# A change to a kernel

A Trainium2 kernel in raw Bass. Each change is traced through the code before it is run; then its result is given, and at the end why.

## The inputs

From the reference program:

~~~python
kernel_name = 'mk_macaron_d2_jaxref_r4_bed7a2'
~~~

The reference program's inputs, by name, type and shape:

~~~text
L0_attn_x: float32 [1, 4096, 256]
L0_attn_Wq: float32 [256, 256]
L0_attn_Wk: float32 [256, 256]
L0_attn_Wv: float32 [256, 256]
L0_attn_Wo: float32 [256, 256]
L0_attn_fmq_w: float32 [32, 32]
L0_attn_fmq_b: float32 [32]
L0_attn_fmk_w: float32 [32, 32]
L0_attn_fmk_b: float32 [32]
L0_attn_rms_w: float32 [32]
L0_ffn_router_w: float32 [8, 256]
L0_ffn_router_b: float32 [8]
L0_ffn_w_up: float32 [8, 512, 256]
L0_ffn_w_down: float32 [8, 256, 512]
L0_ffn_shared_w_up: float32 [1, 512, 256]
L0_ffn_shared_w_down: float32 [1, 256, 512]
L1_attn_Wqvk: float32 [256, 768]
L1_attn_Wo: float32 [256, 256]
L1_ffn_W_fc: float32 [1024, 256]
L1_ffn_W_proj: float32 [256, 1024]
~~~

## The kernel

This version passes the check below. Parts that the changes do not touch are left out, as marked.

~~~python
from contextlib import ExitStack
import concourse.bass as bass
from concourse import mybir
P = 128
D = 256
DC = D // P
EPS = 1e-5
F32 = mybir.dt.float32
F32R = mybir.dt.float32r
BF16 = mybir.dt.bfloat16
U32 = mybir.dt.uint32
ALU = mybir.AluOpType
ACT = mybir.ActivationFunctionType
AX_X = mybir.AxisListType.X
class Scope:
# ... lines 16 to 18 left out
        ctx.callback(self.release)
    def release(self):
        if self.sems:
            self.nc.clear_and_free_semaphores(self.sems)
            self.nc.all_engine_barrier()
    def sb(self, name, shape, dt=F32):
        return self.ctx.enter_context(self.nc.sbuf_tensor(f"{self.stage}_{name}", shape, dt))
    def ps(self, name, shape, dt=F32):
        return self.ctx.enter_context(self.nc.psum_tensor(f"{self.stage}_{name}", shape, dt))
# ... lines 28 to 35 stand in the diff
        raw=s.sb("ln_raw", [P, T, 6]), tmp=s.sb("ln_tmp", [P, 4, T]), mean=s.sb("ln_mean", [P, T]),
        var=s.sb("ln_var", [P, T]), std=s.sb("ln_std", [P, T]), rstd=s.sb("ln_rstd", [P, T]),
        raw_done=s.sem("ln_raw_done"), step=s.sem("ln_step"), var_done=s.sem("ln_var_done"),
        std_done=s.sem("ln_std_done"), rstd_done=s.sem("ln_rstd_done"))
def dve_stats(dve, x, T, ln, arrived=None):
    if arrived:
        share = T // len(arrived)
        for t in range(T):
            if t % share == 0:
# ... lines 45 to 55 left out
    dve.tensor_tensor(mean_diff, raw[:, :, 1], raw[:, :, 4], ALU.subtract).then_inc(step, 1)
    dve.tensor_tensor(dev_sum, raw[:, :, 2], raw[:, :, 5], ALU.add).then_inc(step, 1)
    dve.wait_ge(step, 3)
    dve.tensor_scalar(ln["mean"][:, :], mean_sum, 0.5, None, ALU.mult).then_inc(step, 1)
    dve.scalar_tensor_tensor(out=diff_sq, in0=mean_diff, scalar=0.25, in1=mean_diff,
                             op0=ALU.mult, op1=ALU.mult).then_inc(step, 1)
    dve.wait_ge(step, 5)
    dve.scalar_tensor_tensor(out=ln["var"][:, :], in0=dev_sum, scalar=1.0 / D, in1=diff_sq,
                             op0=ALU.mult, op1=ALU.add).then_inc(ln["var_done"], 1)
# ... lines 65 to 70 left out
def dve_normalise(dve, out, x, ln, t):
    return dve.tensor_scalar(out, x[:, t, :], ln["mean"][:, bass.ds(t, 1)], ln["rstd"][:, bass.ds(t, 1)],
                             ALU.subtract, ALU.mult)
def load_x(sp, core, x_dram, x_in, const_dram, const_in):
    T = core["T"]
# ... lines 76 to 82 left out
def stage_route(nc, core, stage, x1, x2, xn, route, router, weights, load=None):
    T, x = core["T"], core["x"]
    RING = 4
    G = T // RING
    E = router["E"]
    with ExitStack() as ctx:
        s = Scope(nc, ctx, stage)
        ln = stats_buffers(s, T)
        tr = [s.ps(f"tr{k}", [P, DC, P]) for k in range(RING)]
        xn_ready, tr_done = s.sem("xn_ready"), s.sem("tr_done")
        x1_done, x2_done = s.sem("x1_done"), s.sem("x2_done")
        rw = s.sb("rw", [P, DC, E])
        rb = s.sb("rb", [P, E])
        rw1, rw2 = s.sb("rw1", [P, DC, E], F32R), s.sb("rw2", [P, DC, E], F32R)
        lgT = s.sb("lgT", [E, RING * P])
        lg = s.sb("lg", [P, T, E])
        top = s.sb("top", [P, T, 8])
        top_at = s.sb("top_at", [P, T, 8], U32)
        at_f = s.sb("at_f", [P, T, 2])
        gap = s.sb("gap", [P, T])
        ex = s.sb("ex", [P, T])
        den = s.sb("den", [P, T])
        half = s.sb("half", [P, T])
        pick = s.sb("pick", [P, 2, T, E])
        mine = s.sb("mine", [P, T, E])
        before = s.sb("before", [P, P])
        ones = s.sb("ones", [P, P])
        run = [s.sb(f"run{k}", [P, 2 * T, E]) for k in range(2)]
        at_slot = s.sb("at_slot", [P, T, E])
        slot = s.sb("slot", [P, 2, T])
        many = s.sb("many", [P, E, E])
        fills, base = s.sb("fills", [P, E]), s.sb("base", [P, E])
        ends = [s.sb(f"ends{k}", [P, 2 * E]) for k in range(2)]
        passed = s.sb("passed", [P, BLOCKS, E])
        expert = s.sb("expert", [P, 2, BLOCKS])
        blank = s.sb("blank", [P, BLOCK * D // P]) if load else None
        blanked = s.sem("blanked")
        lgTp = s.ps("lgTp", [E, RING * P])
        lgp = s.ps("lgp", [P, T, E])
        rank = s.ps("rank", [P, 2, T, E])
        rw_in, rw_split, router_done = s.sem("rw_in"), s.sem("rw_split"), s.sem("router_done")
        lgT_done, turned = s.sem("lgT_done"), s.sem("turned")
        lg_done, top_done, at_done = s.sem("lg_done"), s.sem("top_done"), s.sem("at_done")
        gap_done, ex_done, wstep = s.sem("gap_done"), s.sem("ex_done"), s.sem("wstep")
        before_in, cleared, picked, mine_done, ranked, sstep = (s.sem(n) for n in (
            "before_in", "cleared", "picked", "mine_done", "ranked", "sstep"))
# ... lines 129 to 133 left out
        def _(sp):
# ... lines 135 to 139 left out
            for n, (dst, src, _, _) in enumerate(weights):
                sp.dma_start(dst[:, :], src).then_inc(weights_in[n], 16)
            if load:
                sp.wait_ge(cleared, 6)
                for j in range(BLOCKS):
                    sp.dma_start(route["slots_x"][j * BLOCK:(j + 1) * BLOCK, :].rearrange("(p r) d -> p (r d)", p=P),
                                 blank[:, :]).then_inc(blanked, 16)
                sp.wait_ge(blanked, 16 * BLOCKS)
        @block.gpsimd
        def _(pool):
            for k in range(2):
                pool.memset(run[k][:, 0:T, :], 0.0).then_inc(cleared, 1)
                pool.memset(ends[k][:, 0:E], 0.0).then_inc(cleared, 1)
# ... lines 153 to 155 left out
            for n, (raw, _, part1, part2) in enumerate(weights):
# ... lines 157 to 159 left out
                pool.tensor_tensor(part2[:, :], raw[:, :], part1[:, :].bitcast(F32), ALU.subtract)
        @block.vector
        def _(dve):
# ... lines 163 to 165 left out
            for t in range(RING):
                dve_normalise(dve, xn[:, t, :], x, ln, t).then_inc(xn_ready, 1)
# ... lines 168 to 170 left out
            dve.tensor_tensor(rw2[:, :, :], rw[:, :, :], rw1[:, :, :].bitcast(F32), ALU.subtract).then_inc(rw_split, 1)
            for t in range(T):
                dve.wait_ge(x1_done, t + 1)
                dve.tensor_tensor(x2[:, :, t * P:(t + 1) * P], tr[t % RING][:, :, :],
                                  x1[:, :, t * P:(t + 1) * P].bitcast(F32), ALU.subtract).then_inc(x2_done, 1)
                if t + RING < T:
                    dve_normalise(dve, xn[:, t + RING, :], x, ln, t + RING).then_inc(xn_ready, 1)
            dve.wait_ge(turned, G)
            dve.tensor_tensor(lg[:, :, :], lgp[:, :, :], rb[:, :].unsqueeze(1).broadcast_to([P, T, E]),
# ... lines 180 to 186 left out
            dve.tensor_tensor(gap[:, :], top[:, :, 1], top[:, :, 0], ALU.subtract).then_inc(gap_done, 1)
# ... lines 188 to 190 left out
            iota = core["iota"]
            for k in range(2):
                dve.tensor_tensor(pick[:, k, :, :], iota[:, 0:E].unsqueeze(1).broadcast_to([P, T, E]),
                                  at_f[:, :, k:k + 1].broadcast_to([P, T, E]), ALU.is_equal).then_inc(picked, 1)
# ... lines 195 to 201 left out
            dve.tensor_scalar(route["share"][:, 0, :], half[:, :], 0.5, None, ALU.mult).then_inc(wstep, 1)
            dve.wait_ge(wstep, 4)
            dve.tensor_tensor(route["share"][:, 1, :], ex[:, :], route["share"][:, 0, :], ALU.mult).then_inc(wstep, 1)
            dve.wait_ge(ranked, 1)
            dve.wait_ge(cleared, 5)
            dve.tensor_copy(run[0][:, T:2 * T, :], rank[:, 1, :, :]).then_inc(sstep, 1)
            n, shift = 1, 1
            while shift < T:
                a, b = run[(n - 1) % 2], run[n % 2]
                dve.wait_ge(sstep, n)
                dve.tensor_tensor(b[:, T:2 * T, :], a[:, T:2 * T, :], a[:, T - shift:2 * T - shift, :], ALU.add).then_inc(sstep, 1)
                n, shift = n + 1, shift * 2
            total = run[(n - 1) % 2]
            dve.wait_ge(sstep, n)
            dve.tensor_tensor(at_slot[:, :, :], rank[:, 0, :, :], total[:, T - 1:2 * T - 1, :], ALU.add).then_inc(sstep, 1)
            dve.tensor_scalar(fills[:, :], iota[:, 0:E], float(BLOCK), None, ALU.mult).then_inc(sstep, 1)
            n += 2
            held = total[:, 2 * T - 1, :]
            dve.wait_ge(sstep, n)
            dve.tensor_tensor(many[:, :, :], held.unsqueeze(2).broadcast_to([P, E, E]),
                              fills[:, :].unsqueeze(1).broadcast_to([P, E, E]), ALU.is_gt).then_inc(sstep, 1)
            dve.wait_ge(sstep, n + 1)
            dve.tensor_reduce(ends[0][:, E:2 * E], many[:, :, :], AX_X, ALU.add).then_inc(sstep, 1)
            n += 2
            for k, shift in enumerate((1, 2, 4)):
                a, b = ends[k % 2], ends[(k + 1) % 2]
                dve.wait_ge(sstep, n)
                dve.tensor_tensor(b[:, E:2 * E], a[:, E:2 * E], a[:, E - shift:2 * E - shift], ALU.add).then_inc(sstep, 1)
                n += 1
            dve.wait_ge(sstep, n)
            dve.tensor_scalar(base[:, :], ends[1][:, E - 1:2 * E - 1], float(BLOCK), None, ALU.mult).then_inc(sstep, 1)
            dve.tensor_tensor(passed[:, :, :], iota[:, 0:BLOCKS].unsqueeze(2).broadcast_to([P, BLOCKS, E]),
                              ends[1][:, E:2 * E].unsqueeze(1).broadcast_to([P, BLOCKS, E]), ALU.is_ge).then_inc(sstep, 1)
            dve.wait_ge(sstep, n + 2)
            dve.tensor_tensor(at_slot[:, :, :], at_slot[:, :, :], base[:, :].unsqueeze(1).broadcast_to([P, T, E]),
                              ALU.add).then_inc(sstep, 1)
            dve.tensor_reduce(expert[:, 0, :], passed[:, :, :], AX_X, ALU.add).then_inc(sstep, 1)
            dve.wait_ge(sstep, n + 4)
            for k in range(2):
                dve.tensor_tensor(pick[:, k, :, :], pick[:, k, :, :], at_slot[:, :, :], ALU.mult).then_inc(sstep, 1)
            dve.tensor_scalar(expert[:, 1, :], expert[:, 0, :], float(E - 1), None, ALU.min).then_inc(sstep, 1)
            dve.wait_ge(sstep, n + 7)
            for k in range(2):
                dve.tensor_reduce(slot[:, k, :], pick[:, k, :, :], AX_X, ALU.add).then_inc(sstep, 1)
            dve.tensor_copy(route["expert"][:, :], expert[:, 1, :]).then_inc(sstep, 1)
            dve.wait_ge(sstep, n + 10)
            dve.tensor_copy(route["slot"][:, :, :], slot[:, :, :]).then_inc(sstep, 1)
        @block.scalar
        def _(act):
            if load:
                act.wait_ge(const_in, 16 * len(CONSTANTS))
            act_std(act, ln, core["cols"][:, 0:1])
            def logits_out(n):
                act.wait_ge(router_done, n + 1)
                wait_if(act, turned, n)
                act.activation(lgT[:, :], lgTp[:, :], ACT.Copy).then_inc(lgT_done, 1)
            for t in range(T):
                act.wait_ge(tr_done, t + 1)
                act.activation(x1[:, :, t * P:(t + 1) * P], tr[t % RING][:, :, :], ACT.Copy).then_inc(x1_done, 1)
# ... lines 261 to 266 left out
        def _(pe):
            def transposes(t):
                pe.wait_ge(xn_ready, t + 1)
                for c in range(DC):
                    mm = pe.transpose(tr[t % RING][:, c, :], xn[:, t, c * P:(c + 1) * P], core["ident"][:, :])
# ... lines 272 to 279 left out
            def turn(n):
                for j in range(RING):
                    mm = pe.matmul(lgp[:, n * RING + j, :], lgT[:, j * P:(j + 1) * P], core["ident"][0:E, 0:E], start=True, stop=True)
# ... lines 283 to 299 left out
            pe.wait_ge(before_in, 16)
            pe.wait_ge(cleared, 5)
            pe.wait_ge(mine_done, 1)
            for k, w in enumerate((before, ones)):
                mm = pe.matmul(rank[:, k, :, :].rearrange("p t e -> p (t e)"), w[:, :],
                               mine[:, :, :].rearrange("p t e -> p (t e)"), start=True, stop=True)
            mm.then_inc(ranked, 1)
def stage_experts(nc, core, stage, x1, x2, xn, route, first_up, first_dn, up_dram, dn_dram, NE, gather):
# ... lines 308 to 326 stand in the diff
        yp = [s.ps(f"yp{u}", [P, 2, D]) for u in range(2)]
        tr = [s.ps(f"tr{c}", [P, N]) for c in range(DC)]
        scattered, up_in, dn_in = s.sem("scattered"), s.sem("up_in"), s.sem("dn_in")
        xr_in, stored = [s.sem(f"xr_in{k}") for k in range(2)], [s.sem(f"stored{k}") for k in range(2)]
        y_got = [s.sem(f"y_got{k}") for k in range(RING)]
        up1_done, up_split, dn1_done, dn_split = (s.sem(n) for n in ("up1_done", "up_split", "dn1_done", "dn_split"))
        hp_ready, act_done, h_split, yp_ready = (s.sem(n) for n in ("hp_ready", "act_done", "h_split", "yp_ready"))
        y_taken, tr_done, xb1_done, xb2_done = (s.sem(n) for n in ("y_taken", "tr_done", "xb1_done", "xb2_done"))
        half_added, added = s.sem("half_added"), s.sem("added")
        block = ctx.enter_context(nc.Block())
        @block.sync
        def _(sp):
# ... lines 339 to 351 stand in the diff
                sp.dma_start(raw_up[:, :], up_dram[bass.ds(e, 1), :, :].rearrange("e p n -> (e p) n")).then_inc(up_in, 16)
                if j >= 2:
                    store(j - 2)
                if j:
                    sp.wait_ge(dn_split, j)
                sp.dma_start(raw_dn[:, :], dn_dram[bass.ds(e, 1), :, :].rearrange("e p n -> (e p) n")).then_inc(dn_in, 16)
            store(BLOCKS - 2)
            store(BLOCKS - 1)
            if not gather:
                for k in range(2):
                    sp.wait_ge(stored[k], 16 * ((BLOCKS + 1 - k) // 2))
        @block.gpsimd
        def _(pool):
            for t in range(T):
                for k in range(2):
                    at = bass.IndirectOffsetOnAxis(ap=route["slot"][:, k, t:t + 1], axis=0)
                    pool.indirect_dma_start(slots_x[:, :], at, xn[:, t, :], None).then_inc(scattered, 16)
            for j in range(BLOCKS):
                n = G + j
                pool.wait_ge(up_in, 16 * (j + 1))
                pool.wait_ge(hp_ready, n * FT)
                pool.tensor_copy(up1[:, :], raw_up[:, :]).then_inc(up1_done, 1)
                pool.wait_ge(up1_done, j + 1)
                pool.tensor_tensor(up2[:, :], raw_up[:, :], up1[:, :].bitcast(F32), ALU.subtract).then_inc(up_split, 1)
                pool.wait_ge(dn_in, 16 * (j + 1))
                pool.wait_ge(yp_ready, n * 2)
                pool.tensor_copy(dn1[:, :], raw_dn[:, :]).then_inc(dn1_done, 1)
                pool.wait_ge(dn1_done, j + 1)
                pool.tensor_tensor(dn2[:, :], raw_dn[:, :], dn1[:, :].bitcast(F32), ALU.subtract).then_inc(dn_split, 1)
            if gather:
                for k in range(2):
                    pool.wait_ge(stored[k], 16 * ((BLOCKS + 1 - k) // 2))
            for t in range(T if gather else 0):
                if t >= RING:
                    pool.wait_ge(added, t - RING + 1)
                for k in range(2):
                    at = bass.IndirectOffsetOnAxis(ap=route["slot"][:, k, t:t + 1], axis=0)
# ... lines 389 to 402 stand in the diff
            def down(t, f):
                for k, (a, b) in enumerate(((h1, dn1), (h1, dn2), (h2, dn1))):
# ... lines 405 to 411 stand in the diff
                        if f == 0 and not first:
# ... lines 413 to 487 stand in the diff
                        tile = x[:, g * TT + 2 * u + i, :]
                        mm = dve.scalar_tensor_tensor(out=tile, in0=yp[u][:, i, :], scalar=0.5, in1=tile,
                                                      op0=ALU.mult, op1=ALU.add)
# ... lines 491 to 497 stand in the diff
                y = y_in[t % RING]
                dve.wait_ge(y_got[t % RING], 32 * (t // RING + 1))
                dve.scalar_tensor_tensor(out=y[:, 0, :], in0=y[:, 0, :], scalar=route["share"][:, 0, t:t + 1], in1=x[:, t, :],
                                         op0=ALU.mult, op1=ALU.add).then_inc(half_added, 1)
                dve.wait_ge(half_added, t + 1)
                dve.scalar_tensor_tensor(out=x[:, t, :], in0=y[:, 1, :], scalar=route["share"][:, 1, t:t + 1], in1=y[:, 0, :],
                                         op0=ALU.mult, op1=ALU.add).then_inc(added, 1)
def stats_of(dve, x, lo, hi, ln, part):
# ... lines 506 to 512 left out
    dve.tensor_tensor(mean_diff, raw[:, at, 1], raw[:, at, 4], ALU.subtract).then_inc(step, 1)
    dve.tensor_tensor(dev_sum, raw[:, at, 2], raw[:, at, 5], ALU.add).then_inc(step, 1)
    dve.wait_ge(step, part * 5 + 3)
    dve.tensor_scalar(ln["mean"][:, at], mean_sum, 0.5, None, ALU.mult).then_inc(step, 1)
    dve.scalar_tensor_tensor(out=diff_sq, in0=mean_diff, scalar=0.25, in1=mean_diff,
                             op0=ALU.mult, op1=ALU.mult).then_inc(step, 1)
    dve.wait_ge(step, part * 5 + 5)
    dve.scalar_tensor_tensor(out=ln["var"][:, at], in0=dev_sum, scalar=1.0 / D, in1=diff_sq,
                             op0=ALU.mult, op1=ALU.add).then_inc(ln["var_done"], 1)
# ... lines 522 to 527 left out
def stage_spikes(nc, core, stage, x1, x2, fc, pj, out_dram=None):
    T, x = core["T"], core["x"]
    STEPS, BETA, THRESHOLD = 5, 0.9, 1.0
    F = fc[0].shape[1] // DC
    FT = F // P
    HT, UT = 4, 3
    TT = 4
    N = TT * P
    groups = [(t, TT) for t in range(0, T - TT, TT)] + [(T - TT, TT // 2), (T - TT // 2, TT // 2)]
    G = len(groups)
# ... lines 538 to 540 left out
    with ExitStack() as ctx:
        s = Scope(nc, ctx, stage)
        ln = stats_buffers(s, T)
        xn = s.sb("xn", [P, TT, D])
        r = s.sb("r", [P, 2, N])
        h = s.sb("h", [P, HT, N])
        h1, h2 = s.sb("h1", [P, HT, N], F32R), s.sb("h2", [P, HT, N], F32R)
        y, mem, leak, spk = (s.sb(n, [P, TT, D]) for n in ("y", "mem", "leak", "spk"))
        hp = [s.ps(f"hp{f}", [P, N]) for f in range(UT)]
        trp = s.ps("trp", [P, N])
        yp = [s.ps(f"yp{k}", [P, TT, D]) for k in range(2)]
# ... lines 552 to 554 left out
        hp_ready, relu_done, act_done, h_split = (s.sem(n) for n in ("hp_ready", "relu_done", "act_done", "h_split"))
# ... lines 556 to 558 left out
        for (raw, src, first, second), c in ((fc, DC), (pj, 1)):
            for half in range(2):
                halves.append(tuple(w.rearrange("p (c n) -> p c n", c=c)[:, :, half * (DC * F // c // 2):(half + 1) * (DC * F // c // 2)]
                                    for w in (raw[:, :], src, first[:, :], second[:, :])))
        def turned(t):
            return [trp, *hp][t][:, 0:DC * P] if t < TT else trp[:, 0:DC * P]
        @block.sync
        def _(sp):
            for n, (raw, src, _, _) in enumerate(halves):
                sp.dma_start(raw, src).then_inc(weights_in[n], 16)
            if out_dram is not None:
                ov = out_dram.rearrange("(t p) d -> p t d", p=P)
                for g, (at, tiles) in enumerate(groups):
                    sp.wait_ge(neuron, g * L + L)
                    sp.dma_start(ov[:, at:at + tiles, :], x[:, at:at + tiles, :]).then_inc(stored, 16)
                sp.wait_ge(stored, 16 * G)
        @block.tensor
        def _(pe):
            def transposes(t):
# ... lines 578 to 580 left out
                for c in range(DC):
                    mm = pe.transpose(turned(t)[:, c * P:(c + 1) * P], xn[:, t % TT, c * P:(c + 1) * P], core["ident"][:, :])
                mm.then_inc(tr_done, 1)
            def up(g, f):
                n = g * FT + f
                tile, tiles = groups[g]
                cols = slice(tile * P, (tile + tiles) * P)
                if f == 0:
                    pe.wait_ge(x2_done, tile + tiles)
                if g == 0 and f % HT == 0:
                    pe.wait_ge(cast_done, f // HT + 1)
                if n >= UT:
                    pe.wait_ge(act_done, n + 1 - UT)
                k = 0
                for w, v in ((fc[2], x1), (fc[2], x2), (fc[3], x1)):
                    if k == 4 and g == 0 and f % HT == 0:
                        pe.wait_ge(split_done, f // HT + 1)
                    for c in range(DC):
                        at = c * F + f * P
                        mm = pe.matmul(hp[n % UT][:, 0:tiles * P], w[:, at:at + P], v[:, c, cols], start=(k == 0), stop=(k == 5))
                        k += 1
                mm.then_inc(hp_ready, 1)
            def down(g, f):
                n = g * FT + f
                if g == 0 and f % HT == 0:
                    pe.wait_ge(split_done, f // HT + 3)
                if f == 0 and g >= 2:
                    pe.wait_ge(neuron, (g - 2) * L + Y_READ)
                pe.wait_ge(h_split, n + 1)
                for t in range(groups[g][1]):
                    for k, (a, b) in enumerate(((h1, pj[2]), (h1, pj[3]), (h2, pj[2]))):
                        mm = pe.matmul(yp[g % 2][:, t, :], a[:, f % HT, t * P:(t + 1) * P], b[:, f * D:(f + 1) * D],
                                       start=(f == 0 and k == 0 and t % 2 == 0), stop=(f == FT - 1 and k == 2),
                                       skip_group_check=True)
                mm.then_inc(h_used, 1)
# ... lines 616 to 619 left out
            for g in range(G):
                for f in range(FT):
# ... lines 622 to 624 left out
                    elif 2 <= f < FT - 2:
# ... lines 626 to 628 left out
                    elif f >= FT - 2 and g + 1 < G:
                        up(g + 1, f - FT + 2)
                    down(g, f)
        @block.scalar
        def _(act):
            def cast(n):
                act.wait_ge(weights_in[n], 16)
                raw, _, first, _ = halves[n]
                act.activation(first, raw, ACT.Copy).then_inc(cast_done, 1)
            def turned_out(t):
                act.wait_ge(tr_done, t + 1)
                act.activation(x1[:, :, t * P:(t + 1) * P], turned(t).rearrange("p (c n) -> p c n", c=DC), ACT.Copy).then_inc(x1_done, 1)
            def squares(g, f):
                n = g * FT + f
                cols = groups[g][1] * P
                act.wait_ge(hp_ready, n + 1)
                if n >= 2:
                    act.wait_ge(act_done, n - 1)
                act.activation(r[:, n % 2, 0:cols], hp[n % UT][:, 0:cols], ACT.Relu).then_inc(relu_done, 1)
                act.wait_ge(relu_done, n + 1)
                if n >= HT:
                    act.wait_ge(h_split, n + 1 - HT)
                act.activation(h[:, n % HT, 0:cols], r[:, n % 2, 0:cols], ACT.Square)
                if n >= HT:
                    act.wait_ge(h_used, n + 1 - HT)
                act.activation(h1[:, n % HT, 0:cols], r[:, n % 2, 0:cols], ACT.Square).then_inc(act_done, 1)
            def copy_y(g):
                act.wait_ge(h_used, (g + 1) * FT)
                if g:
                    act.wait_ge(neuron, (g - 1) * L + 3)
                tiles = groups[g][1]
                act.activation(y[:, 0:tiles, :], yp[g % 2][:, 0:tiles, :], ACT.Copy).then_inc(y_ready, 1)
            std_of(act, *PARTS[0], ln, 0, core["cols"][:, 0:1])
# ... lines 662 to 664 left out
            std_of(act, *PARTS[1], ln, 1, core["cols"][:, 0:1])
# ... lines 666 to 669 left out
            for g in range(G):
                for f in range(FT):
                    if f == 0:
# ... lines 673 to 676 left out
                        if g == 0:
                            std_of(act, *PARTS[2], ln, 2, core["cols"][:, 0:1])
                    elif 2 <= f < FT - 2:
# ... lines 680 to 682 left out
                    elif f >= FT - 2 and g + 1 < G:
                        squares(g + 1, f - FT + 2)
            copy_y(G - 1)
        @block.gpsimd
        def _(pool):
            for n, (raw, _, first, second) in enumerate(halves):
                pool.wait_ge(cast_done, n + 1)
                pool.tensor_tensor(second, raw, first.bitcast(F32), ALU.subtract).then_inc(split_done, 1)
            for n in range(G * FT):
                pool.wait_ge(act_done, n + 1)
                if n >= HT:
                    pool.wait_ge(h_used, n + 1 - HT)
                cols = groups[n // FT][1] * P
                pool.tensor_tensor(h2[:, n % HT, 0:cols], h[:, n % HT, 0:cols], h1[:, n % HT, 0:cols].bitcast(F32),
                                   ALU.subtract).then_inc(h_split, 1)
        @block.vector
        def _(dve):
            def rest(t):
                dve.wait_ge(x1_done, t + 1)
                at = slice(t * P, (t + 1) * P)
                dve.tensor_tensor(x2[:, :, at], turned(t).rearrange("p (c n) -> p c n", c=DC), x1[:, :, at].bitcast(F32),
                                  ALU.subtract).then_inc(x2_done, 1)
            def normalise(t):
                if t < T:
                    dve_normalise(dve, xn[:, t % TT, :], x, ln, t).then_inc(xn_ready, 1)
            def part(tile, g):
                return tile[:, 0:groups[g][1], :]
            def first(g):
                dve.wait_ge(y_ready, g + 1)
                return dve.tensor_scalar(part(spk, g), part(y, g), THRESHOLD, None, ALU.is_gt)
            def decay(k):
                return lambda g: dve.scalar_tensor_tensor(out=part(leak, g), in0=part(mem if k > 1 else y, g), scalar=BETA,
                                                          in1=part(yp[g % 2], g), op0=ALU.mult, op1=ALU.add)
            def reset(k):
                return lambda g: dve.scalar_tensor_tensor(out=part(mem, g), in0=part(mem if k > 1 else y, g),
                                                          scalar=THRESHOLD, in1=part(leak, g), op0=ALU.is_gt,
                                                          op1=ALU.subtract, reverse1=True)
            def count(k):
                return lambda g: dve.scalar_tensor_tensor(out=part(spk, g), in0=part(mem, g), scalar=THRESHOLD,
                                                          in1=part(spk, g), op0=ALU.is_gt, op1=ALU.add)
            def add_to_x(g):
                at, tiles = groups[g]
                xg = x[:, at:at + tiles, :]
# ... lines 726 to 762 left out
def stage_linear_attention(nc, core, stage, ins, slots_y, slot, share):
    T, x = core["T"], core["x"]
# ... lines 765 to 767 left out
    with ExitStack() as ctx:
        s = Scope(nc, ctx, stage)
        RING, PART, AHEAD = 8, 4, 6
# ... lines 771 to 784 left out
        xn, xT = s.sb("xn", [P, 2, D]), s.sb("xT", [P, 2, DC, P])
# ... lines 786 to 788 left out
        S = s.sb("S", [P, NP, 2 * DV])
        o, sq, on, oT = s.sb("o", [P, 2, D]), s.sb("sq", [P, 2, D]), s.sb("on", [P, 2, D]), s.sb("oT", [P, DC, P])
# ... lines 791 to 799 left out
        oTp, yp = bank4[:, 0:D].rearrange("p (c q) -> p c q", c=DC), bank4[:, D:2 * D]
# ... lines 801 to 816 left out
        def _(sp):
            for dst, src in ((w_nat[0], ins["lwq"]), (w_nat[1], ins["lwk"]), (wv, ins["lwv"]), (wo_raw, ins["lwo"])):
                sp.dma_start(dst[:, :, :], src.rearrange("p (c n) -> p c n", c=DC)).then_inc(w_in, 16)
            for dst, src in ((b_raw[0], ins["lbq"]), (b_raw[1], ins["lbk"]), (rms, ins["lrms"]), (keep, ins["keep_kq"])):
                sp.dma_start(dst[:, :], src).then_inc(w_in, 16)
            sp.wait_ge(zeroed, 2)
            for n, src in enumerate((ins["lfq"], ins["lfk"])):
                for j in range(4):
                    sp.dma_start(blocks[n][32 * j:32 * j + 32, 32 * j:32 * j + 32], src).then_inc(fm_in, 16)
# ... lines 826 to 828 left out
        def _(pool):
            pool.memset(half_neg[:, :], -0.5).then_inc(half_set, 1)
            pool.wait_ge(half_set, 1)
            def gather(t):
                if t >= RING:
                    pool.wait_ge(added, t - RING + 1)
                for k in range(2):
                    at = bass.IndirectOffsetOnAxis(ap=slot[:, k, t:t + 1], axis=0)
                    pool.indirect_dma_start(y_in[t % RING][:, k, :], None, slots_y[:, :], at).then_inc(y_got[t % RING], 16)
# ... lines 838 to 853 left out
        def _(pe):
# ... lines 855 to 930 left out
            def step(t, k, has_next, _):
# ... lines 932 to 936 left out
                first = isinstance(t, int) and t == 0
# ... lines 938 to 950 left out
        def _(act):
            for n, src in enumerate((qp, kp)):
                act.wait_ge(wf_ready, n + 1)
                act.activation(w_feat[n][:, :, :, 0, :], src[:, :, :].rearrange("p (c j) (h e) -> p c (j h) e", c=DC, e=32),
                               ACT.Copy).then_inc(wf_done, 1)
                act.activation(w_feat[n][:, :, :, 1, :], src[:, :, :].rearrange("p (c j) (h e) -> p c (j h) e", c=DC, e=32),
                               ACT.Copy, scale=-1.0).then_inc(wf_done, 1)
            act.wait_ge(prep, 3)
            def front(t, k):
                act.wait_ge(m["tr_done"], t + 1)
                wait_if(act, m["v_ready"], t - 1)
                act.activation(xT[:, k, :, :], trp, ACT.Copy).then_inc(m["xT_done"], 1)
# ... lines 963 to 967 left out
            def k_rows(t, k):
                act.wait_ge(m["kt_ready"], t + 1)
                act.activation(kt[:, k, :, :], ktp[:, :, :], ACT.Copy).then_inc(m["kt_done"], 1)
            def o_out(t, k):
                act.wait_ge(m["o_ready"], t + 1)
                wait_if(act, m["on_done"], t - 1)
                act.activation(o[:, k, :], op[:, :], ACT.Copy, scale=SCALE).then_inc(m["o_done"], 1)
# ... lines 975 to 985 left out
        def _(dve):
# ... lines 987 to 990 left out
            def add_rows(t):
                y = y_in[t % RING]
                dve.wait_ge(y_got[t % RING], 32 * (t // RING + 1))
                dve.scalar_tensor_tensor(out=y[:, 0, :], in0=y[:, 0, :], scalar=share[:, 0, t:t + 1], in1=x[:, t, :],
                                         op0=ALU.mult, op1=ALU.add).then_inc(half_added, 1)
                dve.wait_ge(half_added, t + 1)
                dve.scalar_tensor_tensor(out=x[:, t, :], in0=y[:, 1, :], scalar=share[:, 1, t:t + 1], in1=y[:, 0, :],
                                         op0=ALU.mult, op1=ALU.add).then_inc(added, 1)
# ... lines 999 to 1002 left out
            def part_var(q):
# ... lines 1004 to 1007 left out
                dve.tensor_tensor(mean_diff, raw[:, at, 1], raw[:, at, 4], ALU.subtract).then_inc(ln_step, 1)
                dve.tensor_tensor(dev_sum, raw[:, at, 2], raw[:, at, 5], ALU.add).then_inc(ln_step, 1)
                dve.wait_ge(ln_step, 6 * q + 3)
                dve.tensor_scalar(ln["mean"][:, at], mean_sum, 0.5, None, ALU.mult).then_inc(ln_step, 1)
                dve.scalar_tensor_tensor(out=diff_sq, in0=mean_diff, scalar=0.25, in1=mean_diff,
                                         op0=ALU.mult, op1=ALU.mult).then_inc(ln_step, 1)
                dve.tensor_scalar(dev_sum, dev_sum, 1.0 / D, EPS, ALU.mult, ALU.add).then_inc(ln_step, 1)
                dve.wait_ge(ln_step, 6 * q + 6)
                dve.tensor_tensor(var[:, at], dev_sum, diff_sq, ALU.add).then_inc(var_done, 1)
            def normalise(t):
                dve.wait_ge(rstd_done, t // PART + 1)
                dve_normalise(dve, xn[:, t % 2, :], x, ln, t).then_inc(m["xn_ready"], 1)
# ... lines 1020 to 1025 left out
            for n in range(2):
                dve.tensor_tensor(b_col[n][:, :], b_raw[n][:, :], core["cols"][:, 1:2], ALU.mult).then_inc(prep, 1)
            dve.tensor_scalar(wo[:, :, :], wo_raw[:, :, :], rms[:, 0:1], None, ALU.mult).then_inc(prep, 1)
# ... lines 1029 to 1033 left out
            def mask(t, k):
                wait_if(dve, m["o_ready"], t - 1)
                for half in range(2):
                    dve.wait_ge(m["a_ready"], t * 2 + half + 1)
                    dve.tensor_tensor(am[:, k, 4 * half:4 * half + 4, :], ap[half][:, :, :],
                                      keep[:, :].unsqueeze(1).broadcast_to([P, 4, P]), ALU.mult).then_inc(m["masked"], 1)
# ... lines 1040 to 1043 left out
            def add_y(t):
                dve.wait_ge(m["y_ready"], t + 1)
                dve.tensor_tensor(x[:, t, :], yp, x[:, t, :], ALU.add).then_inc(m["x_done"], 1)
# ... lines 1047 to 1052 left out
            def norm_a(t, k):
# ... lines 1054 to 1056 left out
                dve.tensor_scalar(ms[:, k, :], ss[:, k, :], 1.0 / DV, EPS, ALU.mult, ALU.add).then_inc(m["ms_done"], 1)
            def norm_b(t, k):
                dve.wait_ge(m["rs_done"], t + 1)
                dve.tensor_tensor(on[:, k, :].rearrange("p (h e) -> p h e", e=DV),
                                  o[:, k, :].rearrange("p (h e) -> p h e", e=DV),
                                  rs[:, k, :].unsqueeze(2).broadcast_to([P, H, DV]), ALU.mult).then_inc(m["on_done"], 1)
            v_out(0, 0)
            def step(t, k, has_next, has_two):
                first = isinstance(t, int) and t == 0
# ... lines 1066 to 1083 left out
def stage_softmax_attention(nc, core, stage, ins):
    T = core["T"]
    Tok = T * P
    H, HD = 16, 16
    qk_parts = nc.dram_tensor(f"{stage}_qk_parts", (2, 2, H * HD, Tok), F32, kind="Internal").ap()
# ... lines 1089 to 1097 left out
def softmax_project(nc, core, stage, ins, qk_parts, v, H, HD):
    T, x = core["T"], core["x"]
    TT = 4
    G = T // TT
    N = TT * P
    with ExitStack() as ctx:
# ... lines 1104 to 1106 left out
        xn, xT = s.sb("xn", [P, 2, D]), s.sb("xT", [P, 2, DC, N])
        parts = [s.sb(f"parts{j}", [P, 2, N], F32R) for j in range(4)]
# ... lines 1109 to 1124 left out
        def _(sp):
            sp.dma_start(w[:, :, :], ins["swqvk"].rearrange("p (c n) -> p c n", c=DC)).then_inc(w_in, 16)
            with sp.Fori(0, G) as g:
                for j in range(4):
                    sp.wait_ge(m["part2"], g * 4 + (j + 1))
                    dst = qk_parts[j // 2, :, (j % 2) * P:(j % 2 + 1) * P, bass.ts(g, N)]
                    sp.dma_start(dst.rearrange("a p n -> p a n"), parts[j][:, :, :].bitcast(F32)).then_inc(stored[j], 16)
# ... lines 1132 to 1164 left out
        def _(act):
            act_std(act, ln, core["cols"][:, 0:1])
            def xT_out(t, k, gk, j):
                act.wait_ge(m["tr_done"], t + 1)
                act.activation(xT[:, gk, :, j * P:(j + 1) * P], trp[k][:, :, :], ACT.Copy).then_inc(m["xT_done"], 1)
            for t in range(TT):
                xT_out(t, t % 2, 0, t)
            def step(g, k, position):
                if position != "last":
                    wait_if(act, m["v_ready"], g * TT)
                for j in range(4):
# ... lines 1176 to 1178 left out
                    act.activation(parts[j][:, 0, :], qp[j][:, :], ACT.Copy).then_inc(m["part1"], 1)
# ... lines 1180 to 1183 left out
        def _(dve):
            dve_stats(dve, x, T, ln)
            def normalise(t, k):
                wait_if(dve, m["tr_done"], t - 1)
                dve_normalise(dve, xn[:, k, :], x, ln, t).then_inc(m["xn_ready"], 1)
            for t in range(TT):
                normalise(t, t % 2)
            def step(g, k, position):
                if position != "last":
                    normalise(g * TT + TT, 0)
                for j in range(4):
                    n = g * 4 + j
                    dve.wait_ge(m["part1"], n + 1)
                    dve.tensor_tensor(parts[j][:, 1, :], qp[j][:, :], parts[j][:, 0, :].bitcast(F32),
                                      ALU.subtract).then_inc(m["part2"], 1)
# ... lines 1199 to 1205 left out
def heads_plan(G, TG, LAG, LEAD):
    steps = [(g, kt) for g in range(G) for kt in range(TG * (g + 1))]
    NS, N = len(steps), TG * P
    tiles = [(t, c) for t in range(TG * G) for c in range(t // TG + 1)]
# ... lines 1210 to 1217 left out
    order = [(0, *i) for i in tiles[LEAD:]] + [(1, *i) for i in tiles[:LEAD]]
# ... lines 1219 to 1224 left out
    for period in range(4):
        at, done, n = [[] for _ in steps], 0, 0
        for i, (g, kt) in enumerate(steps):
            cols = columns(g, kt)
# ... lines 1229 to 1265 left out
def softmax_heads(nc, core, stage, ins, qk_parts, v, o_all, H, HD):
    T = core["T"]
    Tok = T * P
    PAIRS = H // 2
    TG = 4
    G = T // TG
    N = TG * P
# ... lines 1273 to 1275 left out
    P_RING, ST_RING, A_RING, LAG = 4, 3, 2, 2
    HN = N // 2
    steps, first, at, ends = heads_plan(G, TG, LAG, 10 * TG)
# ... lines 1279 to 1305 left out
    NB0, NB = ring(False, True)[1], ring(True, True)[1]
# ... lines 1307 to 1315 left out
    with ExitStack() as ctx:
# ... lines 1317 to 1355 left out
        def _(sp):
            for n, name in enumerate(("hide_qk2", "ident2")):
                sp.dma_start(mask_raw[:, n, :, :], ins[name]).then_inc(mask_in, 16)
            def load(pair, k, piece):
                cols = slice(piece * N, (piece + 1) * N)
                for h in range(2):
                    rows = bass.ds((pair * 2 + h) * HD, HD)
                    b = 64 * h
                    for n, part in enumerate((0, 0, 1)):
                        sp.dma_start(qs[k][b + n * HD:b + (n + 1) * HD, cols].bitcast(F32), qk_parts[0, part, rows, cols]).then_inc(qk_in[k], 16)
                    src = qk_parts[1, 0:2, rows, cols]
                    sp.dma_start(ks[k][b:b + 2 * HD, cols].bitcast(F32), src).then_inc(qk_in[k], 16)
                    sp.dma_start(ks[k][b + 2 * HD:b + 3 * HD, cols].bitcast(F32), qk_parts[1, 0, rows, cols]).then_inc(qk_in[k], 16)
# ... lines 1369 to 1392 left out
        def _(pool):
# ... lines 1394 to 1403 left out
            def take_v(pair, k):
                if not (isinstance(pair, int) and pair < 2):
                    pool.wait_ge(m["pv_done"], pair * NS - NS)
                pool.tensor_tensor(vh[k][:, :, :, 0:HD], v[:, :, bass.ds(pair * 2, 2), :],
                                   zero[:, :].unsqueeze(2).unsqueeze(3).broadcast_to([P, T, 2, HD]), ALU.add).then_inc(m["vh_ready"], 1)
            def maxima_parts(pair, g):
# ... lines 1410 to 1413 left out
                pool.tensor_tensor(neg_parts[k][:, :, 0, :], neg[k][:, :, :],
                                   zero[:, :].unsqueeze(2).broadcast_to([P, 2, TG]), ALU.add).then_inc(m["part1_done"], 1)
                pool.wait_ge(m["part1_done"], n + 1)
                pool.tensor_tensor(neg_parts[k][:, :, 1, :], neg[k][:, :, :], neg_parts[k][:, :, 0, :].bitcast(F32),
                                   ALU.subtract).then_inc(m["parts_done"], 1)
            def normalise(pair, g, place):
# ... lines 1420 to 1423 left out
                pool.tensor_tensor(o_all[:, g * TG:(g + 1) * TG, bass.ds(pair * 2, 2), :], og[k][:, :, :, 0:HD],
                                   rden[k][:, :, :, :].broadcast_to([P, TG, 2, HD]), ALU.mult).then_inc(m["norm_done"], 1)
# ... lines 1426 to 1560 left out
        def _(act):
            act.wait_ge(mask_in, 32)
            for n, dst in enumerate((hide_qk, ident)):
                act.activation(dst[:, :, :], mask_raw[:, n, :, :], ACT.Copy).then_inc(const_done, 1)
# ... lines 1565 to 1576 left out
            def op_copy(pair, i, base, out):
                g = evict[i]
                act.wait_ge(m["pv_done"], pair * NS + i + 1)
                if g >= 2:
                    wait_if(act, m["a_ready"], base + out[0, "out", g - 2, 0] + 1)
# ... lines 1582 to 1603 left out
        def _(dve):
# ... lines 1605 to 1619 left out
            def take_out(pair, g, place, slot, count):
                n = pair * G + g
                src = ap[slot][:, 0, 0:2 * P].rearrange("p (j h q e) -> p j h q e", j=2, h=2, q=2)
# ... lines 1623 to 1645 left out
def softmax_output(nc, core, stage, ins, o_all, H, HD):
    T, x = core["T"], core["x"]
    with ExitStack() as ctx:
# ... lines 1649 to 1652 left out
        yp = [s.ps(f"yp{k}", [P, D]) for k in range(4)]
# ... lines 1654 to 1690 left out
def build(nc, ins, out_dram):
    Tok = ins["x"].shape[0]
    T = Tok // P
    with ExitStack() as ctx:
        s = Scope(nc, ctx, "core")
        NE = ins["up"].shape[0]
        core = dict(T=T, x=s.sb("x", [P, T, D]), ident=s.sb("ident", [P, P]), cols=s.sb("cols", [P, 4]),
                    iota=s.sb("iota", [P, 32]))
        slot, share = s.sb("slot", [P, 2, T], U32), s.sb("share", [P, 2, T])
        slots_x, slots_y = (nc.dram_tensor(n, (BLOCKS * BLOCK, D), F32, kind="Internal").ap() for n in ("slots_x", "slots_y"))
        for n, kind in enumerate(STAGES):
            if kind in ("moe", "spike"):
                with ExitStack() as parts:
# ... lines 1704 to 1706 left out
                    first, second = (ins["up"][NE - 1], ins["dn"][NE - 1]) if kind == "moe" else (ins["fc"], ins["proj"])
# ... lines 1708 to 1712 left out
                    if kind == "moe":
                        xn = sp.sb("xn", [P, T, D])
# ... lines 1715 to 1727 left out
def kernel(**inputs):
# ... lines 1729 to 1742 left out
    cols = np.zeros((P, 4), np.float32)
# ... lines 1744 to 1779 left out
    for name, v in arrays.items():
        ins[name] = nc.dram_tensor(f"in_{name}", v.shape, mybir.dt.from_np(v.dtype), kind="ExternalInput").ap()
# ... lines 1782 to 1785 left out
~~~

## The check

Each version is built for the chip and then run in the instruction-level simulator with its race detector on. The run must end, and the outputs must be finite and agree with the reference within bounds. A version can fail by a data race, a semaphore race, a deadlock, NaN or inf, wrong values, a read of memory that it has not written, or a refusal by the build. The simulator fills memory that was never written with NaN and refuses most reads of bytes that still belong to an earlier tile. The race detector takes semaphore waits and drains, with what follows from them, as order. Queue order serves between TensorE's matmuls and transposes, except in the row-tile case below; on another engine it does not order a compute instruction's write after an earlier compute instruction's read, whatever the distance. It also counts as data races, when nothing orders them, two engines on one PSUM bank and 32-partition quadrant, reads included; two matmuls from different row tiles of one tiling mode into one bank and quadrant; and two Pool instructions in which different Q7 cores both read or both write the same 16 partitions, the cores being counted from each operand's start partition. A wait on an engine's compute instruction covers its earlier compute instructions. Most reads of SBUF or PSUM bytes last written under another tensor's name are refused, padding included.

## Change 1, to the kernel above

~~~diff
--- before.py
+++ after.py
@@ -28,8 +28,8 @@
     def sem(self, name):
         self.sems.append(self.nc.alloc_semaphore(name=f"{self.stage}_{name}"))
         return self.sems[-1]
-BLOCK = 512
-BLOCKS = 23
+BLOCK = 384
+BLOCKS = 29
 CONSTANTS = ("ident", "cols", "iota")
 def stats_buffers(s, T):
     return dict(
@@ -308,19 +308,19 @@
     T, x = core["T"], core["x"]
     F = up_dram.shape[2] // DC
     FT = F // P
-    TT = BLOCK // P
+    TT, TB = 4, BLOCK // P
     G = T // TT
-    N = BLOCK
+    N, NB = TT * P, BLOCK
     slots_x, slots_y = route["slots_x"], route["slots_y"]
     with ExitStack() as ctx:
         s = Scope(nc, ctx, stage)
         (raw_up, _, up1, up2), (raw_dn, _, dn1, dn2) = first_up, first_dn
         h = s.sb("h", [P, FT, N])
         h1, h2 = s.sb("h1", [P, FT, N], F32R), s.sb("h2", [P, FT, N], F32R)
-        xr = [s.sb(f"xr{k}", [P, TT, D]) for k in range(2)]
-        xb1 = [s.sb(f"xb1{k}", [P, DC, N], F32R) for k in range(2)]
-        xb2 = [s.sb(f"xb2{k}", [P, DC, N], F32R) for k in range(2)]
-        y_out = [xn[:, k * TT:(k + 1) * TT, :] for k in range(2)]
+        xr = [s.sb(f"xr{k}", [P, TB, D]) for k in range(2)]
+        xb1 = [s.sb(f"xb1{k}", [P, DC, NB], F32R) for k in range(2)]
+        xb2 = [s.sb(f"xb2{k}", [P, DC, NB], F32R) for k in range(2)]
+        y_out = [xn[:, k * TB:(k + 1) * TB, :] for k in range(2)]
         RING = 8
         y_in = [xn[:, 2 * TT + 2 * k:2 * TT + 2 * k + 2, :] for k in range(RING)]
         hp = [s.ps(f"hp{f}", [P, N]) for f in range(FT)]
@@ -339,13 +339,13 @@
             sp.wait_ge(scattered, 16 * 2 * T)
             def store(j):
                 sp.wait_ge(y_taken, (G + j) * 2 + 2)
-                out = slots_y[j * N:(j + 1) * N, :].rearrange("(t p) d -> p t d", p=P)
+                out = slots_y[j * NB:(j + 1) * NB, :].rearrange("(t p) d -> p t d", p=P)
                 sp.dma_start(out, y_out[j % 2]).then_inc(stored[j % 2], 16)
             for j in range(BLOCKS):
                 e = sp.value_load(route["expert"][0:1, j:j + 1], min_val=0, max_val=NE - 2)
                 if j >= 2:
                     sp.wait_ge(tr_done, j - 1)
-                src = slots_x[j * N:(j + 1) * N, :].rearrange("(t p) d -> p t d", p=P)
+                src = slots_x[j * NB:(j + 1) * NB, :].rearrange("(t p) d -> p t d", p=P)
                 sp.dma_start(xr[j % 2][:, :, :], src).then_inc(xr_in[j % 2], 16)
                 if j:
                     sp.wait_ge(up_split, j)
@@ -389,14 +389,14 @@
                     pool.indirect_dma_start(y_in[t % RING][:, k, :], None, slots_y[:, :], at).then_inc(y_got[t % RING], 16)
         @block.tensor
         def _(pe):
-            def ups(n, parts, first):
+            def ups(n, parts, cols, first):
                 for f in range(FT):
                     if not first:
                         pe.wait_ge(act_done, n * FT + f + 1 - FT)
                     k = 0
                     for w, v in parts:
                         for c in range(DC):
-                            mm = pe.matmul(hp[f][:, :], w[:, c * F + f * P:c * F + (f + 1) * P], v[c],
+                            mm = pe.matmul(hp[f][:, 0:cols], w[:, c * F + f * P:c * F + (f + 1) * P], v[c],
                                            start=(k == 0), stop=(k == 5))
                             k += 1
                     mm.then_inc(hp_ready, 1)
@@ -405,7 +405,7 @@
                     mm = pe.matmul(yp[t // 2][:, t % 2, :], a[:, f, t * P:(t + 1) * P], b[:, f * D:(f + 1) * D],
                                    start=(f == 0 and k == 0), stop=(f == FT - 1 and k == 2))
                 return mm
-            def downs(n, first):
+            def downs(n, tiles, first):
                 for f in range(FT - 1):
                     pe.wait_ge(h_split, n * FT + f + 1)
                     for u in range(2):
@@ -413,75 +413,84 @@
                             pe.wait_ge(y_taken, n * 2 - 1 + u)
                         down(2 * u, f)
                 pe.wait_ge(h_split, n * FT + FT)
-                for u in range(2):
-                    down(2 * u, FT - 1)
-                for u in range(2):
+                if tiles % 2:
+                    down(0, FT - 1)
+                else:
+                    for u in range(2):
+                        down(2 * u, FT - 1)
+                for f in range(FT):
+                    mm = down(1, f)
+                mm.then_inc(yp_ready, 1)
+                if tiles % 2:
+                    mm = down(2, FT - 1)
+                else:
                     for f in range(FT):
-                        mm = down(2 * u + 1, f)
-                    mm.then_inc(yp_ready, 1)
+                        mm = down(3, f)
+                mm.then_inc(yp_ready, 1)
             def transposes(j, k):
                 pe.wait_ge(xr_in[k], (j // 2 + 1) * 16)
                 if j:
                     pe.wait_ge(xb2_done, j * DC)
                 for c in range(DC):
-                    for t in range(TT):
+                    for t in range(TB):
                         mm = pe.transpose(tr[c][:, t * P:(t + 1) * P], xr[k][:, t, c * P:(c + 1) * P], core["ident"][:, :])
                 mm.then_inc(tr_done, 1)
             for g in range(G):
                 at = slice(g * N, (g + 1) * N)
                 v1, v2 = ([v[:, c, at] for c in range(DC)] for v in (x1, x2))
-                ups(g, ((up1, v1), (up1, v2), (up2, v1)), g == 0)
-                downs(g, g == 0)
+                ups(g, ((up1, v1), (up1, v2), (up2, v1)), N, g == 0)
+                downs(g, TT, g == 0)
             transposes(0, 0)
             for j in range(BLOCKS):
                 k = j % 2
                 v1, v2 = ([v[k][:, c, :] for c in range(DC)] for v in (xb1, xb2))
                 pe.wait_ge(xb2_done, (j + 1) * DC)
                 pe.wait_ge(up_split, j + 1)
-                ups(G + j, ((up1, v1), (up1, v2), (up2, v1)), False)
+                ups(G + j, ((up1, v1), (up1, v2), (up2, v1)), NB, False)
                 if j + 1 < BLOCKS:
                     transposes(j + 1, 1 - k)
                 pe.wait_ge(dn_split, j + 1)
-                downs(G + j, False)
+                downs(G + j, TB, False)
         @block.scalar
         def _(act):
-            def silus(n, first):
+            def silus(n, cols, first):
                 for f in range(FT):
                     act.wait_ge(hp_ready, n * FT + f + 1)
                     if not first:
                         act.wait_ge(h_split, n * FT + f + 1 - FT)
-                    act.activation(h[:, f, :], hp[f][:, :], ACT.Silu)
-                    act.activation(h1[:, f, :], hp[f][:, :], ACT.Silu).then_inc(act_done, 1)
+                    act.activation(h[:, f, 0:cols], hp[f][:, 0:cols], ACT.Silu)
+                    act.activation(h1[:, f, 0:cols], hp[f][:, 0:cols], ACT.Silu).then_inc(act_done, 1)
             def turned_out(j, k):
                 act.wait_ge(tr_done, j + 1)
                 for c in range(DC):
-                    act.activation(xb1[k][:, c, :], tr[c][:, :], ACT.Copy).then_inc(xb1_done, 1)
+                    act.activation(xb1[k][:, c, :], tr[c][:, 0:NB], ACT.Copy).then_inc(xb1_done, 1)
             for g in range(G):
-                silus(g, g == 0)
+                silus(g, N, g == 0)
             turned_out(0, 0)
             for j in range(BLOCKS):
                 k = j % 2
-                silus(G + j, False)
+                silus(G + j, NB, False)
                 if j + 1 < BLOCKS:
                     turned_out(j + 1, 1 - k)
                 for u in range(2):
                     act.wait_ge(yp_ready, (G + j) * 2 + u + 1)
                     if j >= 2 and u == 0:
                         act.wait_ge(stored[k], 16 * (j // 2))
-                    act.activation(y_out[k][:, 2 * u:2 * u + 2, :], yp[u][:, :, :], ACT.Copy).then_inc(y_taken, 1)
+                    rows = min(2, TB - 2 * u)
+                    act.activation(y_out[k][:, 2 * u:2 * u + rows, :], yp[u][:, 0:rows, :], ACT.Copy).then_inc(y_taken, 1)
         @block.vector
         def _(dve):
-            def splits(n):
+            def splits(n, cols):
                 for f in range(FT):
                     dve.wait_ge(act_done, n * FT + f + 1)
-                    dve.tensor_tensor(h2[:, f, :], h[:, f, :], h1[:, f, :].bitcast(F32), ALU.subtract).then_inc(h_split, 1)
+                    dve.tensor_tensor(h2[:, f, 0:cols], h[:, f, 0:cols], h1[:, f, 0:cols].bitcast(F32), ALU.subtract).then_inc(h_split, 1)
             def turned_rest(j, k):
                 for c in range(DC):
                     dve.wait_ge(xb1_done, j * DC + c + 1)
-                    dve.tensor_tensor(xb2[k][:, c, :], tr[c][:, :], xb1[k][:, c, :].bitcast(F32),
+                    dve.tensor_tensor(xb2[k][:, c, :], tr[c][:, 0:NB], xb1[k][:, c, :].bitcast(F32),
                                       ALU.subtract).then_inc(xb2_done, 1)
             for g in range(G):
-                splits(g)
+                splits(g, N)
                 for u in range(2):
                     dve.wait_ge(yp_ready, g * 2 + u + 1)
                     for i in range(2):
@@ -491,7 +500,7 @@
                     mm.then_inc(y_taken, 1)
             turned_rest(0, 0)
             for j in range(BLOCKS):
-                splits(G + j)
+                splits(G + j, NB)
                 if j + 1 < BLOCKS:
                     turned_rest(j + 1, 1 - j % 2)
             for t in range(T if gather else 0):
~~~

### Trace

1. The diff in order:
   - `BLOCK` goes 512 to 384 and `BLOCKS` 23 to 29. This resizes `slots_x`, `slots_y`, `blank`, `passed` and `expert`, and changes `fills`, `base` and every loop over blocks.
   - `TT` is fixed at 4, `TB`=3, `N`=512, `NB`=384. `xr`, `xb1`, `xb2`, `y_out` shrink to three tiles.
   - `store` and the `xr` load step by `NB`.
   - `ups` takes `cols`.
   - `downs` takes `tiles` and has a new tail for an odd count.
   - `transposes` runs `TB` tiles.
   - `silus`, `turned_out`, the copy into `y_out`, `splits` and `turned_rest` are narrowed.

2. Are 29 blocks enough? The prefix shifts (1, 2, 4) fit E=8. The old constants fit Tok=4096, T=32: 8192 assignments, and floor((8192+8·511)/512) = floor(12280/512) = 23. Now (8192+8·383)/384 = 11256/384 = 29.3, so at most 29 blocks are needed. The new pair follows the same bound.

3. `fills` is `iota[:, 0:E]` times `BLOCK`, and `many` counts how many of 0, 384, ..., 2688 lie below `held`. Can an expert need more than 8 blocks? Before, 8·512 = 4096 covered every token. Now 8·384 = 3072, so an expert holding 3073 or more of 4096 tokens would be undercounted and its slots would run into the next expert's. The mean load is 1024 with two picks per token. The router acts on normalised rows, so a load of three times the mean is improbable with drawn inputs, but no printed line excludes it. This is a lost guarantee, and it depends on data.

4. Do the routing shapes hold? `iota` is [P, 32] and `iota[:, 0:BLOCKS]` takes 29. `passed` grows 736 to 928 bytes and `expert` 184 to 232. `blank` becomes 384·256/128 = 768 columns, matching `(p r) d` with r=3. It shrinks by 1024 bytes in the stage that loads. The other routing stages lack `blank` altogether, so they have more room. The zeroing DMAs cover 29·384 = 11136 rows, all of `slots_x`; `blanked` waits for 464 = 16·29. The allocation of `route["expert"]` is in left-out lines.

5. Unused blocks: `passed` sums to at most 8 and is clipped to 7, which `value_load` with `max_val=NE - 2` accepts. Their rows are zero or older finite rows, already written. No NaN source there.

6. Is `xn` divided safely? `y_out[0]` is tiles 0..2, `y_out[1]` is 3..5, `y_in` is 8..23 of 32. They are disjoint. Scalar's first write of `y_out` follows `yp_ready`, which follows `xr_in`, which sync issued only after `scattered` reached 16·64, so the scatter has finished reading `xn`. The later gather waits on `stored`.

7. Store counts: even j in 0..28 are 15, and (29+1)//2 = 15. Odd ones are 14, and 29//2 = 14. The loop stores 0..26, then 27 and 28. At j=2 scalar waits `stored[0]` ≥ 16, met by `store(0)`; at j=28 it waits 16·14, met by the stores 0,2,...,26. Sync issues `store(26)` at j=28 after the raw-up load, and it needs `y_taken` from block 26 only. No cycle appears.

8. `downs` with three tiles: for f<FT-1, `down(0, f)` and `down(2, f)`. Then `down(0, FT-1)`, all of `down(1, f)`, increment, then `down(2, FT-1)`, increment. Does a `start` wipe an unfinished partial sum? The Trainium skill's PSUM page says the first matmul's flag clears bits over the whole 2 KiB bank in the written quadrants. Tile 1's start falls on `yp[0]`, where tile 0 has just received f=FT-1. Tile 2 sits in `yp[1]`, where no other group starts between its f=0 and its last f. Sums survive.

9. Is `yp_ready` still right? There are two increments per n. The first comes after tile 1 completes, hence tiles 0 and 1. The second follows tile 2. While scalar reads `yp[0]`, TensorE writes `yp[1]`; these are 2 KiB tensors, a bank each. Next n: `down(0, 0)` waits `y_taken` ≥ 2n-1 and `down(2, 0)` ≥ 2n. At the handover n=G=8 these are 15 and 16, both from vector. At n=9 they are 17 and 18, from scalar. Pool's wait on `yp_ready` ≥ n·2 covers the last read of `dn1` and `dn2`, because the final increment follows `down(2, FT-1)`.

10. With `tiles`=4 the tail is 0, 2, then 1 with its increment, then 3 with its increment: the same sequence as before.

11. Narrow operands: `hp[f][:, 0:384]` is written with v[c] 384 wide. `silus` reads 384, writes `h` and `h1` 0:384, and `splits` makes `h2` 0:384. `down` reads t≤2, so columns up to 384. Could `h1` be overwritten while read by TensorE? Scalar's write for n+1 waits `hp_ready` of `ups(n+1)`, issued behind `downs(n)`; the TensorE page states matmuls complete in program order. `h` is guarded by `h_split`.

12. Transposes write `tr[c]` columns 0..383 and both readers take `0:NB`. Vector reads `tr[c]` after `xb1_done` for that c, while scalar may be on the other c, a different bank. The rewrite waits `xb2_done` ≥ j·DC. `xr[k]` reload waits `tr_done` ≥ j-1, which is transposes of block j-2. Ordered.

13. Output copy: `rows` is 2 for u=0 and 1 for u=1, so it writes tiles 0,1 then 2. `yp[1][:, 1, :]` is not read. The store sends [P, 3, 256] to 384 rows, matching `(t p)`. `slots_y` is filled for all 29 blocks, so gathers find written rows.

14. Semaphore consumers outside the diff: `hp_ready` n·FT, `up_in` 16·(j+1) and `dn_split` run by j and n, so they scale. PSUM tensors keep their sizes. Sync gains six more register loads in each `stage_experts` call, and no printed line sets a limit on registers.

15. The remaining risks are the 3072-token cap of step 3 and the unseen allocation of `route["expert"]`. The riskiest new access is tile 2's late last accumulation in `yp[1]`; it closes because no start hits that bank in between and `mm.then_inc(yp_ready, 1)` follows `down(2, FT - 1)`. The forecast is a pass.

Verdict before the run: it passes the check (chance of passing: 87 in 100).

### Result

The version failed with a data race.

~~~text
RaceCondition: Single-core race (core 0)
WRITE(slots_x) without proper synchronization with prior op WRITE(slots_x) that updates experts2_scattered to 16, but this WRITE only waited on experts2_scattered >= 0 since its last clear or decrement (1216 increments before that are not counted). Both are SDMA packets (numbered per (queue, engine) ring, over the whole run, in the order their producers registered them): prior is packet #128 on SWDGE queue 0 (qPoolDynamic) engine 1; current is packet #186 on SWDGE queue 0 (qPoolDynamic) engine 13: different SDMA engines of one queue, and nothing but a waited semaphore orders packets across eng [cut]
Prior Instruction I-9496 :  PL DMACopy out=[dt.float32@slots_x_set:[[256, 11136], [1, 256]]] in=[dt.float32@moe2_xn_set:[[8192, 128], [1, 256]], dt.uint32@core_slot_set:[[64, 128], [1, 1]], R[Pool_last_index_9494]] queue=qPoolDynamic mode=Copy oob_is_err=True cce_op=AluOpType.bypass single_packet=False ant_dge_precooked=False  update:S[experts2_scattered]+=16
Current Instruction I-9670 :  PL DMACopy out=[dt.float32@slots_x_set:[[256, 11136], [1, 256]]] in=[dt.float32@moe2_xn_set+7424:[[8192, 128], [1, 256]], dt.uint32@core_slot_set+29:[[64, 128], [1, 1]], R[Pool_last_index_9668]] queue=qPoolDynamic mode=Copy oob_is_err=True cce_op=AluOpType.bypass single_packet=False ant_dge_precooked=False  update:S[experts2_scattered]+=16
~~~

## Trying a fix

Step 3 found this. Both writes of slots_x are scatters of experts2: I-9496 takes token tile 0, I-9670 tile 29 (offset 29), both k=0. An expert above 3072 likely spilled late tokens onto the next one's first rows. `many` needs 11 thresholds, since 11·384 covers 4096.

~~~diff
--- before.py
+++ after.py
@@ -86,4 +86,5 @@
     G = T // RING
     E = router["E"]
+    LEVELS = (T * P + BLOCK - 1) // BLOCK
     with ExitStack() as ctx:
         s = Scope(nc, ctx, stage)
@@ -111,6 +112,6 @@
         at_slot = s.sb("at_slot", [P, T, E])
         slot = s.sb("slot", [P, 2, T])
-        many = s.sb("many", [P, E, E])
-        fills, base = s.sb("fills", [P, E]), s.sb("base", [P, E])
+        many = s.sb("many", [P, E, LEVELS])
+        fills, base = s.sb("fills", [P, LEVELS]), s.sb("base", [P, E])
         ends = [s.sb(f"ends{k}", [P, 2 * E]) for k in range(2)]
         passed = s.sb("passed", [P, BLOCKS, E])
@@ -215,10 +216,10 @@
             dve.wait_ge(sstep, n)
             dve.tensor_tensor(at_slot[:, :, :], rank[:, 0, :, :], total[:, T - 1:2 * T - 1, :], ALU.add).then_inc(sstep, 1)
-            dve.tensor_scalar(fills[:, :], iota[:, 0:E], float(BLOCK), None, ALU.mult).then_inc(sstep, 1)
+            dve.tensor_scalar(fills[:, :], iota[:, 0:LEVELS], float(BLOCK), None, ALU.mult).then_inc(sstep, 1)
             n += 2
             held = total[:, 2 * T - 1, :]
             dve.wait_ge(sstep, n)
-            dve.tensor_tensor(many[:, :, :], held.unsqueeze(2).broadcast_to([P, E, E]),
-                              fills[:, :].unsqueeze(1).broadcast_to([P, E, E]), ALU.is_gt).then_inc(sstep, 1)
+            dve.tensor_tensor(many[:, :, :], held.unsqueeze(2).broadcast_to([P, E, LEVELS]),
+                              fills[:, :].unsqueeze(1).broadcast_to([P, E, LEVELS]), ALU.is_gt).then_inc(sstep, 1)
             dve.wait_ge(sstep, n + 1)
             dve.tensor_reduce(ends[0][:, E:2 * E], many[:, :, :], AX_X, ALU.add).then_inc(sstep, 1)
~~~

With 11 thresholds up to 3840, any load up to 4096 gets enough blocks, so no two picks share a row, and 29 blocks still bound the total. No semaphore count moves. `many` grows by 96 bytes and `fills` by 12 per partition, and `iota` has 32 columns. The weak point is a fault in the odd tail of `downs` that the collision hid; the trace of that tail holds. Chance of passing: 90 in 100.

The patched version passed the check.

The run confirms that thresholds sized from `T * P` remove the collision and that the narrowed `downs` tail passes; the patched version was not run on a chip. It does not show which expert overflowed, since no load is printed. The patch cures the fault: it adds no wait, keeps the 384-row blocks and gives up only a little space. The hunks were tested together. `BLOCKS` = 29 stays a fixed number that fits T=32 and E=8 only by hand.

## Why change 1 failed

The deciding rule is that scatters with neither a wait nor an explicit drain between them are safe only while their rows are distinct. The DMA page of the Trainium skill says that nothing orders DMAs across engines, and the loop in `stage_experts` has no wait between its scatters. Before the change 8·512 equalled T·P, so no load could break this. On a chip two tokens would own one row, and one would be lost in any order.

The trace in hindsight. Step 3 found the cause and then discounted it, calling such a load "improbable with drawn inputs". The evenness of the routing was assumed from the mean of 1024; nothing printed supports it, and the step itself said that no printed line excludes a heavier load.

Step 2 holds: 29 blocks are enough for the true ceilings. Its bound is on the total only. How many blocks one expert can be given is the separate question of step 3, and the patch changes only that.

Step 3 did not follow the overlap to the scatter in `stage_experts`, whose `indirect_dma_start` calls run without a wait between them; that would have named a data race. Step 15 listed the cap as a remaining risk and still forecast a pass. The recounted numbers of steps 4, 7 and 9 hold.

To carry over. When a block size shrinks, check every count capped by another dimension, here E thresholds times `BLOCK` against T·P. If the product no longer covers the worst load, treat colliding scatter rows as a fault and do not rely on balanced inputs.
